# A change to a kernel

A Trainium2 kernel in raw Bass. Each change is traced through the code before it is run; then its result is given, and at the end why.

## The inputs

From the reference program:

~~~python
kernel_name = 'mk_perceiver_d1_seqx_r8_b33bd4'
~~~

The reference program's inputs, by name, type and shape:

~~~text
x: float32 [4, 128, 128]
ctx_1024: float32 [4, 2048, 128]
L0_xattn_w_q: float32 [128, 1024]
L0_xattn_w_k: float32 [128, 1024]
L0_xattn_w_v: float32 [128, 1024]
L0_xattn_w_o: float32 [1024, 128]
L0_attn_W_Q: float32 [8, 128, 16]
L0_attn_W_K: float32 [8, 128, 16]
L0_attn_W_V: float32 [8, 128, 16]
L0_attn_W_G: float32 [128, 128]
L0_attn_W_O: float32 [128, 128]
L0_attn_gn_weight: float32 [128]
L0_attn_gn_bias: float32 [128]
L0_ffn_q_nw: float32 [255, 128]
L0_ffn_q_nb: float32 [255]
L0_ffn_q_w1: float32 [256, 128, 16]
L0_ffn_q_b1: float32 [256, 16]
L0_ffn_q_w2: float32 [256, 16, 128]
L0_ffn_q_b2: float32 [256, 128]
L0_ffn_k_nw: float32 [255, 128]
L0_ffn_k_nb: float32 [255]
L0_ffn_k_w1: float32 [256, 128, 16]
L0_ffn_k_b1: float32 [256, 16]
L0_ffn_k_w2: float32 [256, 16, 128]
L0_ffn_k_b2: float32 [256, 128]
L0_ffn_v_nw: float32 [255, 128]
L0_ffn_v_nb: float32 [255]
L0_ffn_v_w1: float32 [256, 128, 16]
L0_ffn_v_b1: float32 [256, 16]
L0_ffn_v_w2: float32 [256, 16, 128]
L0_ffn_v_b2: float32 [256, 128]
L0_ffn_f_nw: float32 [255, 128]
L0_ffn_f_nb: float32 [255]
L0_ffn_f_w1: float32 [256, 128, 16]
L0_ffn_f_b1: float32 [256, 16]
L0_ffn_f_w2: float32 [256, 16, 128]
L0_ffn_f_b2: float32 [256, 128]
~~~

## The kernel

This version passes the check below. Parts that the changes do not touch are left out, as marked.

~~~python
import concourse.bass as bass
from concourse import mybir
from contextlib import ExitStack
F32 = mybir.dt.float32
F32R = mybir.dt.float32r
BF16 = mybir.dt.bfloat16
I32 = mybir.dt.int32
ALU = mybir.AluOpType
ACT = mybir.ActivationFunctionType
AXX = mybir.AxisListType.X
P = 128
D = 128
B = 4
NK = 2048
H, DH = 16, 64
HEADS = B * H
PAIRS = HEADS // 2
PPB = H // 2
KT = NK // P
CH = 4
KPC = KT // CH
RH, RE = 8, 16
LEAVES, NODES, DEPTH, LW = 256, 255, 8, 16
NCH = LEAVES // P
W1 = D * LW
UP_ROW = W1 + LW
DOWN_ROW = W1 + D
EPS = 1e-5
QSCALE = DH ** -0.5
FSCALE = D ** -0.5
PE_AT = dict(of="PE", xn1_t=42, qk=43, vg=44, score0=45, score1=46, yv=47, gated_t=50, wo=51, xf_t=53.5,
             logits=54, logits_v=56, paths=55, path_v=57, qk_t=66, att=67.5, attp_t=68, attv=71, y_t=72, logits_f=73,
             path_f=73.5)
ACT_AT = dict(of="ACT", xn1_t=43, vg=45, square=48, gated_t=51, xf_t=54, down0=62, down1=64, down2=68, qk_t=67,
              att=68, attp_t=69, y_t=72, gelu=82, load_exp=83, down3=84)
DVE_AT = dict(of="DVE", x1=41, xn1=42, rope=44, silu=45, decay0=46, decay1=47, norm=49, x2=52, xf=53, turns=55, turns_v=57, pick=56,
              pick_v=58, hid0=61, hid1=62, hid2=67, out0=65, out1=66, attmax=68, y=72, turns_f=73,
              pick_f=74, hid3=81)
POOL_AT = dict(of="Pool", root1=41, rope=44, mask_q=44, gain=47, gate=49, root2=52, gather_up01=56, gather_up2=58,
               gather_down01=56, up0=59, up1=60, relu0=61, weigh0=61, up2=65, relu1=62, gather_down2=63, weigh1=62,
               fold0=64, relu2=66, fold1=64, weigh2=66, fold2=67, out2=67, res=72, gather3=74, up3=77, weigh3=85, fold3=86,
               out3=86)
BEFORE_LAST_AT = {
    ("PE", "qk_t"): 72, ("PE", "att"): 73.5, ("PE", "v_half"): 73, ("PE", "v_rest"): 76, ("PE", "attp_t"): 76, ("PE", "attv"): 79, ("PE", "y_t"): 80,
    ("PE", "logits_f"): 81, ("PE", "path_f"): 82,
    ("ACT", "qk_t"): 73, ("ACT", "att"): 76, ("ACT", "attp_t"): 77, ("ACT", "v_sum_copy"): 78, ("ACT", "y_t"): 81, ("ACT", "gelu"): 105,
    ("ACT", "down3"): 106,
    ("DVE", "attmax"): 75, ("DVE", "y"): 80, ("DVE", "turns_f"): 82, ("DVE", "pick_f"): 83, ("DVE", "hid3"): 100,
    ("Pool", "res"): 82, ("Pool", "gather3"): 83, ("Pool", "up3"): 1000, ("Pool", "weigh3"): 1000, ("Pool", "fold3"): 1000,
    ("Pool", "out3"): 1000,
    ("PE", "third_sum"): 107,
    ("DVE", "hid2"): 1000,
    ("DVE", "out0"): 1000,
    ("DVE", "out1"): 1000,
    ("DVE", "own3"): 1000,
    ("ACT", "down1"): 1000,
    ("ACT", "down2"): 66,
    ("ACT", "load_exp"): 1000,
    ("ACT", "third_copy"): 108,
    ("Pool", "gather_down2"): 63,
    ("Pool", "up2"): 63,
    ("Pool", "fold0"): 64,
    ("Pool", "fold1"): 65,
    ("Pool", "relu2"): 66,
    ("Pool", "weigh2"): 66,
    ("Pool", "fold2"): 1000,
    ("Pool", "out2"): 1000,
}
LAST_AT = {
    ("ACT", "load_exp"): 1000, ("PE", "xf_t"): 53,
    ("DVE", "gate"): 51, ("Pool", "mask_q"): 1000,
    ("PE", "vg"): 43, ("DVE", "silu"): 48, ("PE", "logits_v"): 54, ("PE", "path_v"): 55, ("DVE", "turns_v"): 55, ("DVE", "pick_v"): 56,
    ("Pool", "gather_up2"): 57, ("Pool", "gather_down01"): 56, ("Pool", "gather_down2"): 57,
    ("Pool", "up1"): 59, ("Pool", "weigh0"): 60, ("Pool", "weigh1"): 62, ("Pool", "up2"): 63, ("Pool", "weigh2"): 66,
    ("Pool", "up3"): 75, ("Pool", "weigh3"): 78,
    ("PE", "sum0"): 64, ("PE", "sum1"): 64, ("PE", "att"): 65, ("PE", "attp_t"): 67, ("PE", "sum2"): 66,
    ("PE", "attv"): 69, ("PE", "sum3"): 80,
    ("ACT", "qk_t"): 65, ("ACT", "att"): 67, ("ACT", "attp_t"): 68, ("ACT", "v_copy"): 69, ("ACT", "gelu"): 80, ("ACT", "down3"): 82, ("ACT", "out_copy"): 83,
    ("DVE", "out0"): 1000, ("DVE", "out1"): 1000, ("DVE", "hid2"): 65, ("DVE", "attmax"): 66,
    ("Pool", "relu1"): 63,
    ("Pool", "fold0"): 64,
    ("Pool", "fold1"): 66,
    ("Pool", "relu2"): 65,
    ("ACT", "down2"): 66,
    ("PE", "y_t"): 71,
    ("PE", "logits_f"): 72,
    ("PE", "path_f"): 73,
    ("ACT", "y_t"): 71,
    ("DVE", "y"): 67,
    ("DVE", "turns_f"): 72,
    ("PE", "sum2_rest"): 68,
    ("ACT", "down0"): 62,
    ("ACT", "down1"): 63,
    ("ACT", "load_gelu"): 72,
    ("ACT", "more2"): 67,
    ("ACT", "last2"): 68,
    ("DVE", "hid0"): 60,
    ("DVE", "hid1"): 62,
    ("DVE", "own3"): 82,
}
LAST = max(int(u) for t in (PE_AT, ACT_AT, DVE_AT, POOL_AT) for u in t.values() if u != t["of"])
SLOTS = H * (B - 1) + LAST // 2 + 1
WARM = {("logits_f", B - 2): 2, ("path_f", B - 2): 1, ("gated_t", B - 1): 4, ("xf_t", B - 1): 12}
WARM_THIRD, WARM_LAST, WARM_BLOCKS = 18, 3, 5
def steps_at(table, slot, place):
    moved = {B - 2: BEFORE_LAST_AT, B - 1: LAST_AT}
    out = []
    for b in range(B):
        own = {k: u for (engine, k), u in moved.get(b, {}).items() if engine == table["of"]}
        out += [(k, b) for k, u in (table | own).items() if k != "of" and 2 * H * b + u == 2 * slot + place]
    return out
def shares(b, t):
    if b == B - 1:
        return ((0, 10, 0), (7, 10, 0), (7, 10, 0), (8, 8, 4))[t]
    return (0, LW, 0) if (b, t) == (B - 2, 3) else (LW, LW // 2, 0)
def query_pair(slot):
    return (slot + 2) // 2 if slot % 2 == 0 and (slot + 2) // 2 < PAIRS else None
def o_pair(slot):
    return (slot - 5) // 2 if slot % 2 and 0 <= (slot - 5) // 2 < PAIRS else None
def wqk_pair(slot):
    return (slot + 3) // 2 if slot % 2 and (slot + 3) // 2 < PPB else None
DRAIN = [
    [("T", HEADS - 2, 0), ("T", HEADS - 2, 1), ("T", HEADS - 1, 0), ("T", HEADS - 1, 1), ("T", HEADS - 2, 2),
     ("T", HEADS - 2, 3), ("X", HEADS + 1, 0), ("T", HEADS - 1, 2), ("T", HEADS - 1, 3)],
    [("X", HEADS + 3, 0)],
]
def ring_items(slot):
    if slot >= HEADS:
        return DRAIN[slot - HEADS] if slot - HEADS < len(DRAIN) else []
    out = [("T", slot - 2, g) for g in range(CH)] if slot >= 2 else []
    if any(pair(slot) is not None for pair in (query_pair, o_pair, wqk_pair)):
        out.append(("X", slot, 0))
    return out
VALUE_PE = {0: ["turn0"], 1: ["join0", "turn1"], 2: ["join1", "turn2"], 3: ["join2"], 4: ["queries"], 6: ["turn3"], 8: ["join3"]}
VALUE_ACT = VALUE_PE | {0: [], 1: ["turn0", "join0", "turn1"]}
FIRST_WARM = 9
VALUE_IN_AV = ("turn0", "turn1", "join1")
BIAS_SLOT, WAYS_SLOT = 18, 20
FIRST_BLOCKS, MORE_BLOCKS = 4, 8
RING, BY_DVE, BY_ACT = {}, {}, {}
for _slot in range(SLOTS):
    for _item in ring_items(_slot):
        RING[_item] = len(RING)
        if _item[0] == "T" or query_pair(_item[1]) is not None or o_pair(_item[1]) is not None:
            BY_DVE[_item] = len(BY_DVE) + 1
        if _item[0] == "X" and wqk_pair(_item[1]) is not None:
            BY_ACT[_item] = len(BY_ACT) + 1
RING_ORDER = list(RING)
def program(nc, x, ctx_rows, ctx_t, wq_t, wk_t, w_v, w_o, w_small, xpos, decay, head_mask, gn_wb, node_w,
            node_b, up_rows, down_rows, leaf_ids, ident_in, out):
    es = ExitStack()
    with es:
        def sb(name, shape, dt=F32):
            return es.enter_context(nc.sbuf_tensor(name, shape, dt))
        def pb(name, shape):
            return es.enter_context(nc.psum_tensor(name, shape, F32))
        def sem(name):
            return es.enter_context(nc.semaphore(name))
        stage = sb("stage", [P, CH, 512])
        ct_hi, ct_lo = sb("ct_hi", [P, NK], F32R), sb("ct_lo", [P, NK], F32R)
        c_hi, c_lo = sb("c_hi", [P, KT, D], F32R), sb("c_lo", [P, KT, D], F32R)
        prob = sb("prob", [P, 2, NK])
        pt_hi = sb("pt_hi", [P, 3, KT // 2, 2 * P], F32R)
        pt_lo = sb("pt_lo", [P, 3, KT // 2, 2 * P], F32R)
        q_hi, q_lo = sb("q_hi", [P, 2, 2 * P], F32R), sb("q_lo", [P, 2, 2 * P], F32R)
        w_room = sb("w_room", [P, 2, DOWN_ROW])
        wqk, wvo = (w_room[:, i, 0:H * D].rearrange("p (h d) -> p h d", h=H) for i in range(2))
        x_sb = sb("x_sb", [P, B, D])
        xn_t = sb("xn_t", [P, B, P])
        av_sb = sb("av_sb", [P, 2 * P])
        chunk_max = sb("chunk_max", [P, 2, 2])
        neg_max = sb("neg_max", [P, HEADS])
        sums = sb("sums", [P, HEADS, 2])
        sum_all = sb("sum_all", [P, HEADS])
        rsum = sb("rsum", [P, HEADS])
        ident = sb("ident", [P, P])
        wsm = sb("wsm", [P, 7, D])
        xp = sb("xp", [P, 4, P])
        dec = sb("dec", [P, RH, P])
        hmask = sb("hmask", [P, RH])
        gn = sb("gn", [P, 2, D])
        nw = sb("nw", [P, 4, LEAVES])
        nb = sb("nb", [P, NCH, 4])
        ways = sb("ways", [P, NCH, LEAVES], BF16)
        lid = sb("lid", [P, 2, LEAVES // 2])
        st6 = sb("st6", [P, B, 6])
        mv = sb("mv", [P, B, 2])
        var = sb("var", [P, RH])
        rstd = sb("rstd", [P, RH])
        half = sb("half", [P, 2, RH])
        x2, xf, y = sb("x2", [P, D]), sb("xf", [P, D]), sb("y", [P, D])
        xn1_sb, tr_sb = sb("xn1_sb", [P, D]), sb("tr_sb", [P, 2, P])
        qk_ab, qk_x = sb("qk_ab", [P, 4, P]), sb("qk_x", [P, 2, P])
        qk_a, qk_b = qk_ab[:, 0:2, :], qk_ab[:, 2:4, :]
        v_sb, silu = sb("v_sb", [P, D]), sb("silu", [P, D])
        qmask = sb("qmask", [P, RH, P])
        sm = qmask
        gsq = sb("gsq", [P, RH])
        yc, ysq, gate, gated = (qk_ab[:, i, :] for i in range(4))
        gain, shift = sb("gain", [P, D]), qk_x[:, 0, :]
        right = sb("right", [P, 3, NCH, P], BF16)
        hit = sb("hit", [P, 3, LEAVES], BF16)
        chosen = sb("chosen", [P, 4])
        idx = sb("idx", [P, 4], I32)
        leaf = [sb("leaf0", [P, UP_ROW])] + [sb(f"leaf{i}", [P, DOWN_ROW]) for i in (1, 2, 3)] + [sb("leaf4", [P, UP_ROW])]
        prob_room = prob[:].rearrange("p a k -> p (a k)")
        wo = leaf[2][0:DH, 0:H * D].rearrange("p (h n) -> p h n", h=H)
        wv = leaf[3][:, 0:H * DH]
        wv_t = leaf[3][0:DH, H * DH:H * DH + 4 * D].rearrange("p (h n) -> p h n", h=4)
        nb_rows = leaf[4][0:4, 0:LEAVES]
        way_t = leaf[1][:, 0:NCH * LEAVES].rearrange("p (c n) -> p c n", c=NCH)
        tier = leaf[1][:, NCH * LEAVES:NCH * LEAVES + P]
        tally = leaf[1][:, NCH * LEAVES + P:NCH * LEAVES + P + NCH]
        wq_rows, wk_rows = (leaf[i][0:DH, 0:H * D].rearrange("p (h d) -> p h d", h=H) for i in (0, 1))
        def by_head(w):
            return w.rearrange("(h p) d -> p h d", p=DH)
        def by_key_tile(chunk):
            return chunk.rearrange("p (k d) -> p k d", d=D)
        def up_rows_at(b, t):
            return leaf[(0, 1, 4, 0 if b == B - 1 else 2)[t]][:, 0:UP_ROW]
        def down_rows_at(b, t):
            if b == B - 1 and t < 3:
                return (prob_room[:, 0:DOWN_ROW], w_room[:, 0, :], w_room[:, 1, :])[t]
            return leaf[(2, 3, 1, 1 if b == B - 1 else 3)[t]][:]
        hid = sb("hid", [P, 4, LW])
        spare = sb("spare", [P, B])
        tree = sb("tree", [P, 4, D])
        att_nm, att_sum, att_r = sb("att_nm", [P, 1]), sb("att_sum", [P, 1]), sb("att_r", [P, 1])
        normed = [xn1_sb[:]] * (B - 1) + [stage[:, 0, 2 * P:3 * P]]
        transposed = [tr_sb[:]] * (B - 1) + [stage[:, 0, 0:2 * P].rearrange("p (a b) -> p a b", a=2)]
        room = sb("res", [P, D])
        res = [room[:]] * (B - 1) + [stage[:, 1, 0:D]]
        xft_room = stage[:, 1, 2 * D:3 * D]
        ys = [y[:]] * (B - 1) + [stage[:, 1, D:2 * D]]
        done = tree[:, 3, :]
        ps_s = pb("ps_s", [P, NK])
        ps_ring = pb("ps_ring", [P, 2, 512])
        ps_av = pb("ps_av", [P, 512])
        ps_m = pb("ps_m", [P, 512])
        ps_rest = [ps_m[:]] * (B - 1) + [ps_s[:, 0:512]]
        xf_ps, y_ps, hid_ps = ps_av[:, 0:D], ps_av[:, D:2 * D], ps_ring[:, 0, 0:4 * LW].rearrange("p (t l) -> p t l", t=4)
        def logits_at(b, t):
            if b == B - 1 and t < 3:
                o = (0, 512, 1536)[t]
                return ps_s[:, o:o + NCH * P]
            return ps_rest[b][:, LEAVES * (t % 2):LEAVES * (t % 2 + 1)]
        def sum_at(t):
            o = (0, P, 512, 1024)[t]
            return ps_s[:, o:o + P]
        def paths_at(b, t):
            if b == B - 1 and t < 3:
                return (ps_s[:, 1024:1024 + LEAVES], ps_ring[:, 0, 0:LEAVES], ps_s[:, NK - LEAVES:NK])[t]
            o = LEAVES * (0, 1, 1, 0)[t]
            return ps_rest[b][:, o:o + LEAVES]
        names = """
            ld_x ld_x_rest ld_ident ld_wqk ld_wqk_next warm_ready ld_st0 ld_st1 ld_st2 ld_st3 ld_wv ld_wo ld_rest got_up0 got_up1 got_up2
            got_up3 got_down0 got_down1 got_down2 got_down3 ct_hi_ready c_hi_ready ct_split_dve stored
            var_ready rstd_ready eg_plus gate_ready xn_ready xnt_done xnt_ready ld_wqk_rest wqk_done wqk_ready
            q0_done q0_ready ct_split c_split s_done negmax_ready exp_done ring_filled ring_free
            ring_taken block_ready own_ready third_blocks third_sum sum_done v_copied ap_scaled v_weighed v_summed roped root_ready gain_ready scaled group_root ysq_ready wv_centred qmask_last hi_done av_done av_taken dve_link pool_link wv_turned wvt_ready wvo_done wvo_ready xn1_ready xn1t_done
            xn1t_ready gatedt_ready xft_ready qkt_ready apt_ready yt_ready qk_done qk_copied
            qkx_ready qmask_ready vg_done v_ready eg_ready silu_ready rsum_ready sc_done
            sm_ready y_done gated_ready gatedt_done wo_done xf_ready xft_done lg_done turned
            walked picked nb_turned nb_ready ways_built tally_ready ways_turned ways_ready up_ready hid_ready h_ready h_last relu_done xf_copied res_ready v_out_ready gelu_done weighed down_ready leaf_taken ff_pre
            xl_ready idx_ready qkt_done at_done nm_ready ap_ready apt_done yv_done y_ready
            yt_done out_ready""".split()
        S = {n: sem(n) for n in names}
        block = es.enter_context(nc.Block())
        def keys_split(b, c):
            if b == 0:
                return S["ct_split_dve" if c % 2 else "ct_split"], c // 2 + 1
            return S["ct_split"], CH * b + c + 1 - CH // 2
        def part(pair, kt):
            return (0, kt) if kt < KT // 2 else (1 + pair % 2, kt - KT // 2)
        def halved(b, t):
            return t != 2
        def h_done(b, t):
            if t == 3:
                return S["gelu_done"], b + 1
            if b == B - 1:
                return S["h_last"], t + 1
            return (S["relu_done"], 2 * b + t) if t else (S["h_ready"], b + 1)
        def by_tree(b, t):
            return 3 * b + (t + 1 if b == B - 1 else max(t, 1))
        def variances(b, i):
            return 3 + 3 * b + i
        def value_room(k):
            return ps_av[:] if k in VALUE_IN_AV else ps_m[:]
        def vg_at(b):
            return ps_s[:, 512:1024] if b == B - 1 else ps_m[:]
        def score_at(b, second):
            return ps_s[:, 1024 + 512 * second:1536 + 512 * second] if b == B - 1 else ps_m[:]
        def y_at(b):
            return ps_av[:, 0:P] if b == B - 1 else ps_m[:, 0:P]
        def masked_queries(engine, second):
            hs = slice(4 * second, 4 * second + 4)
            q = qk_x[:, 0:1, :].to_broadcast([P, 4, P])
            own_rows = hmask[:, hs].rearrange("p (h o) -> p h o", o=1).to_broadcast([P, 4, P])
            return engine.tensor_tensor(qmask[:, hs, :], q, own_rows, ALU.mult)
        def store(sp, b):
            sp.wait_ge(S["out_ready"], b + 1)
            sp.dma_start(out[b], done).then_inc(S["stored"], 16)
        @block.sync
        def _(sp):
            def load_ct(i):
                b, c = i // CH, i % CH
                if b:
                    sp.wait_ge(S["c_split"], CH * (b - 1) + c + 1)
                sp.dma_start(stage[:, c, :], ctx_t[b, :, 512 * c:512 * (c + 1)]).then_inc(S[f"ld_st{c}"], 16)
            def load_c(i):
                b, c = i // CH, i % CH
                sp.wait_ge(*keys_split(b, c))
                rows = ctx_rows[b, 512 * c:512 * (c + 1), :]
                sp.dma_start(by_key_tile(stage[:, c, :]), rows.rearrange("(k p) d -> p k d", p=P))\
                    .then_inc(S[f"ld_st{c}"], 16)
# ... lines 316 to 345 left out
        def _(pe):
            def mm(o, l, r, start=True, stop=True):
                return nc.tensor.matmul(o, l, r, start=start, stop=stop)
            def ring_slot(item):
                i = RING[item]
                if i >= 2:
                    before = RING_ORDER[i - 2]
                    if before in BY_DVE:
                        pe.wait_ge(S["ring_free"], BY_DVE[before])
                    if before in BY_ACT:
                        pe.wait_ge(S["ring_taken"], BY_ACT[before])
                return ps_ring[:, i % 2, :]
            def warm(count):
                for i in range(count):
                    mm(ps_ring[:, 1, :], ways[:, 0, 0:P], ways[:].rearrange("p c n -> p (c n)"))
            def node_logits(b, t, x_t):
                o = logits_at(b, t)
                for c in range(NCH):
                    last = mm(o[:, P * c:P * (c + 1)], nw[:, t, P * c:P * (c + 1)], x_t)
                return last
            def tree_paths(b, t):
                for c in range(NCH):
                    last = mm(paths_at(b, t), right[:, t % 3, c, :], ways[:, c, :], c == 0, c == NCH - 1)
                return last
            def leaf_sum(t, pieces=None):
                rows, n = down_rows_at(B - 1, t), shares(B - 1, t)[1]
                o = sum_at(t)
                def add(block, first=False, last=False):
                    return mm(o, block, ident[:], first, last) if t < 2 else mm(o, ident[:], block, first, last)
                def by_act(first, end):
                    for l in range(first, end):
                        pe.wait_ge(S["block_ready"], 10 * t + l + 1)
                        last = add(rows[:, D * l:D * (l + 1)], False, t < 3 and l == n - 1)
                    return last
# ... lines 380 to 389 left out
                if pieces in (None, 1):
                    if t == 3:
                        by_act(n // 2, n)
                    pe.wait_ge(S["down_ready"], 2 * (B - 1) + t + 1)
                    for l in range(n, LW - shares(B - 1, t)[2]):
                        add(rows[:, D * l:D * (l + 1)])
                    if t == 3:
                        pe.wait_ge(S["own_ready"], 1)
                        for l in range(LW - shares(B - 1, t)[2], LW):
                            last = add(rows[:, D * l:D * (l + 1)], False, l == LW - 1)
                    else:
                        last = by_act(n // 2, n)
                    last.then_inc(S["sum_done"], 1)
            def value_sum(by_pool):
                rows, o = down_rows_at(B - 2, 2), ps_av[:, 2 * P:3 * P]
                if by_pool:
# ... lines 406 to 408 left out
                    pe.wait_ge(S["v_weighed"], 1)
                    for l in range(LW // 2, LW):
                        mm(o, ident[:], rows[:, D * l:D * (l + 1)], False, False)
                else:
                    pe.wait_ge(S["weighed"], 4 * (B - 2) + 3)
                    for l in range(LW // 2):
                        last = mm(o, ident[:], rows[:, D * l:D * (l + 1)], False, l == LW // 2 - 1)
                    last.then_inc(S["v_summed"], 1)
            def third_sum():
                rows, o = down_rows_at(B - 2, 3), ps_m[:, 2 * P:3 * P]
                pe.wait_ge(S["res_ready"], B - 1)
                mm(o, ident[:], res[B - 2], True, False)
                warm(WARM_THIRD)
                pe.wait_ge(S["got_down3"], 16 * (B - 1))
                mm(o, ident[:], rows[:, W1:DOWN_ROW], False, False)
                for l in range(shares(B - 2, 3)[1]):
                    pe.wait_ge(S["third_blocks"], l + 1)
                    last = mm(o, ident[:], rows[:, D * l:D * (l + 1)], False, l == shares(B - 2, 3)[1] - 1)
                last.then_inc(S["third_sum"], 1)
            def turn_ways():
                pe.wait_ge(S["nb_ready"], 1)
                pe.wait_ge(S["tally_ready"], 1)
                for c in range(NCH):
                    for half_no in range(NCH):
                        at = P * (NCH * c + half_no)
                        last = nc.tensor.transpose(ps_m[:, at:at + P], way_t[:, half_no, P * c:P * (c + 1)], ident[:])
                last.then_inc(S["ways_turned"], 1)
            def turn_biases():
                pe.wait_ge(S["ld_rest"], 16 * 8)
                pe.wait_ge(S["wvo_ready"], 4)
                pe.wait_ge(S["ways_built"], 1)
                for c in range(NCH):
                    last = nc.tensor.transpose(ps_m[:, 4 * c:4 * c + 4], nb_rows[:, P * c:P * (c + 1)], ident[0:4, 0:4])
                last.then_inc(S["nb_turned"], 1)
            def rest(k, b):
# ... lines 444 to 469 left out
                elif k in ("score0", "score1"):
                    second = int(k == "score1")
                    if b == B - 1 and not second:
                        pe.wait_ge(S["qmask_last"], 1)
# ... lines 474 to 524 left out
                elif k in ("sum0", "sum1", "sum3"):
                    leaf_sum(int(k[3]))
                elif k == "sum2":
                    leaf_sum(2, 0)
# ... lines 529 to 581 left out
            def transposes(n, g):
                pe.wait_ge(S["exp_done"], 2 * n + g // 2 + 1)
                o = ring_slot(("T", n, g))
                for i in range(KPC):
                    k = (KPC * g + i) * P
                    last = nc.tensor.transpose(o[:, i * P:(i + 1) * P], prob[:, n % 2, k:k + P], ident[:])
                last.then_inc(S["ring_filled"], 1)
            def context_half(pair, half_no):
                b = pair // PPB
                pe.wait_ge(S["ring_free"], BY_DVE[("T", 2 * pair + 1, 2 * half_no + 1)])
                if pair % PPB == 0:
                    pe.wait_ge(S["c_split"], CH * b + 2 * (half_no + 1))
                if half_no == 0 and pair >= 1:
                    pe.wait_ge(S["av_taken"], pair)
                context_quarter(pair, 2 * half_no)
                context_quarter(pair, 2 * half_no + 1).then_inc(S["av_done"], 1)
            def context_quarter(pair, quarter):
                for kt in range(KPC * quarter, KPC * (quarter + 1)):
                    pp, row = part(pair, kt)
                    first, end = kt == 0, kt == KT - 1
                    mm(ps_av[:, 0:2 * P], c_hi[:, kt, :], pt_hi[:, pp, row, :], first, False)
                    mm(ps_av[:, 0:2 * P], c_hi[:, kt, :], pt_lo[:, pp, row, :], False, False)
                    last = mm(ps_av[:, 0:2 * P], c_lo[:, kt, :], pt_hi[:, pp, row, :], False, end)
                return last
            def queries(pair, o):
                for j in range(2):
                    last = mm(o[:, j * P:(j + 1) * P], wqk[:, (2 * pair + j) % H, :], xn_t[:, pair // PPB, :])
                return last
            def outputs(pair, o):
                pe.wait_ge(S["av_taken"], pair + 1)
                for j in range(2):
                    last = mm(o[:, j * P:(j + 1) * P], av_sb[:, j * P:(j + 1) * P], wvo[:, (2 * pair + j) % H, :])
                return last
# ... lines 615 to 637 left out
            def wqk_products(pair, o):
                for j in range(2):
                    last = mm(o[:, j * D:(j + 1) * D], wq_rows[:, 2 * pair + j, :], wk_rows[:, 2 * pair + j, :])
                return last
            def value_products(k):
                if k == "queries":
# ... lines 644 to 648 left out
                    return
                i = int(k[4])
                o = value_room(k)
                if k[:4] == "turn":
# ... lines 653 to 742 left out
        def _(act):
            def rest(k, b):
# ... lines 745 to 771 left out
                    o = vg_at(b)
                    nc.scalar.copy(v_sb[:], o[:, 0:P]).then_inc(S["v_ready"], 1)
                    nc.scalar.copy(gate, o[:, P:2 * P])
                    nc.scalar.activation(silu[:], o[:, P:2 * P], ACT.Exp, scale=-1.0).then_inc(S["eg_ready"], 1)
                    act.wait_ge(S["eg_ready"], b + 1)
                    nc.scalar.add(silu[:], silu[:], 1.0).then_inc(S["eg_plus"], 1)
                elif k == "square":
                    act.wait_ge(S["y_done"], b + 1)
                    nc.scalar.square(ysq, y_at(b)).then_inc(S["ysq_ready"], 1)
                elif k == "gated_t":
                    act.wait_ge(S["gatedt_done"], b + 1)
                    nc.scalar.copy(tr[:, 1, :], m[:, P:2 * P]).then_inc(S["gatedt_ready"], 1)
                elif k == "xf_t":
                    act.wait_ge(S["xft_done"], b + 1)
                    nc.scalar.copy(xft_room if b == B - 1 else tr[:, 0, :], m[:, 0:P]).then_inc(S["xft_ready"], 1)
                    if b == B - 1:
                        nc.scalar.copy(xf_ps, xf[:]).then_inc(S["xf_copied"], 1)
                elif k == "qk_t":
                    if b == B - 1:
                        act.wait_ge(S["sum_done"], 2)
                    else:
                        act.wait_ge(S["qkt_done"], b + 1)
                    nc.scalar.copy(tr.rearrange("p a b -> p (a b)"), m[:, 0:2 * P])\
                        .then_inc(S["qkt_ready"], 1)
                elif k == "att":
                    act.wait_ge(S["nm_ready"], b + 1)
                    nc.scalar.activation(xn1, m[:, 2 * P:3 * P], ACT.Exp, bias=att_nm[:], scale=FSCALE,
                                         accum_out=att_sum[:]).then_inc(S["ap_ready"], 1)
                elif k == "attp_t":
                    act.wait_ge(S["apt_done"], b + 1)
                    nc.scalar.copy(tr[:, 0, :], m[:, 3 * P:4 * P]).then_inc(S["apt_ready"], 1)
                elif k == "y_t":
                    act.wait_ge(S["yt_done"], b + 1)
                    nc.scalar.copy(tr[:, 1, :], m[:, P:2 * P]).then_inc(S["yt_ready"], 1)
                    if b == B - 1:
                        act.wait_ge(S["yv_done"], b + 1)
                        nc.scalar.copy(ys[b], y_ps).then_inc(S["y_ready"], 1)
                elif k == "gelu":
                    if b < B - 1:
                        act.wait_ge(S["hid_ready"], 3 * b + 3)
                    else:
                        act.wait_ge(S["ff_pre"], 1)
                    nc.scalar.activation(hid[:, 3, :], hid[:, 3, :], ACT.Gelu).then_inc(S["gelu_done"], 1)
            def down_part(b, t, first, end):
                if first == 0:
                    act.wait_ge(*h_done(b, t))
                    act.wait_ge(S[f"got_down{t}"], 16 * (b + 1))
                w = down_rows_at(b, t)
                for l in range(first, end):
                    last = nc.scalar.activation(w[:, D * l:D * (l + 1)], w[:, D * l:D * (l + 1)], ACT.Copy,
                                                scale=hid[:, t, l:l + 1])
                    if b == B - 1:
                        last.then_inc(S["block_ready"], 1)
                    elif (b, t) == (B - 2, 3):
                        last.then_inc(S["third_blocks"], 1)
                if end == shares(b, t)[1] and b < B - 1 and (b, t) != (B - 2, 3):
                    last.then_inc(S["weighed"], 1)
            def upper_pt(n, g):
                i = RING[("T", n, g)]
                act.wait_ge(S["ring_filled"], i + 1)
                pp, row = part(n // 2, KPC * g)
                nc.scalar.copy(pt_hi[:, pp, row:row + KPC, P * (n % 2):P * (n % 2 + 1)],
                               ps_ring[:, i % 2, :].rearrange("p (k q) -> p k q", k=KPC)).then_inc(S["hi_done"], 1)
            def take_context(pair):
                act.wait_ge(S["av_done"], 2 * pair + 2)
                nc.scalar.copy(av_sb[:], ps_av[:, 0:2 * P]).then_inc(S["av_taken"], 1)
            def upper_ct(i):
                b, c = i // CH, i % CH
                act.wait_ge(S[f"ld_st{c}"], 16 * (2 * b + 1))
                if b:
                    act.wait_ge(S["s_done"], CH * (H * b - 1) + c + 1)
                nc.scalar.copy(ct_hi[:, 512 * c:512 * (c + 1)], stage[:, c, :]).then_inc(S["ct_hi_ready"], 1)
            def upper_c(i):
                b, c = i // CH, i % CH
                act.wait_ge(S[f"ld_st{c}"], 16 * (2 * b + 2))
                if b:
                    act.wait_ge(S["av_done"], 2 * PPB * b - 1 + c // 2)
                nc.scalar.copy(c_hi[:, KPC * c:KPC * (c + 1), :], by_key_tile(stage[:, c, :]))\
                    .then_inc(S["c_hi_ready"], 1)
            act.dma_start(wq_rows[:, 0:2, :], by_head(wq_t)[:, 0:2, :]).then_inc(S["ld_wqk"], 16)
            act.dma_start(ident[:], ident_in).then_inc(S["ld_ident"], 16)
            act.dma_start(wq_rows[:, 2:4, :], by_head(wq_t)[:, 2:4, :]).then_inc(S["ld_wqk_next"], 16)
            act.dma_start(wk_rows[:, 2:4, :], by_head(wk_t)[:, 2:4, :]).then_inc(S["ld_wqk_next"], 16)
            def wqk_scaled(first, count, src):
                return nc.scalar.activation(wqk[:, first:first + count, :], src.rearrange("p (h d) -> p h d", d=D),
                                            ACT.Copy, scale=QSCALE)
            def value_copy(k):
                if k == "queries":
                    act.wait_ge(S["xnt_done"], 2)
                    nc.scalar.copy(xn_t[:, 1:B, :].rearrange("p b t -> p (b t)"), ps_m[:, P:B * P])\
                        .then_inc(S["xnt_ready"], 1)
                    return
                i = int(k[4])
                o = value_room(k)
                if k[:4] == "turn":
                    act.wait_ge(S["wv_turned"], i + 1)
                    nc.scalar.copy(wv_t.rearrange("p h n -> p (h n)"), o[0:DH, :])\
                        .then_inc(S["wvt_ready"], 1)
                else:
                    act.wait_ge(S["wvo_done"], i + 1)
                    nc.scalar.copy(wvo[:, 4 * i:4 * i + 4, :].rearrange("p h n -> p (h n)"), o)\
                        .then_inc(S["wvo_ready"], 1)
            act.wait_ge(S["wqk_done"], 1)
            wqk_scaled(0, 2, ps_av[:, 0:2 * D]).then_inc(S["wqk_ready"], 1)
            upper_ct(0)
            act.wait_ge(S["q0_done"], 1)
            nc.scalar.copy(q_hi[:, 0, :], ps_m[:, 2 * P:4 * P]).then_inc(S["hi_done"], 1)
            for c in range(1, CH):
                upper_ct(c)
            act.wait_ge(S["wqk_done"], 2)
            wqk_scaled(2, 2, ps_m[:, 0:2 * D]).then_inc(S["wqk_ready"], 1)
            for s in range(SLOTS):
                n = s - 1
                if s % H == 0 and 0 < s // H < B:
                    upper_ct(CH * (s // H) + 2)
                    upper_ct(CH * (s // H) + 3)
                if 0 <= n < HEADS:
                    act.wait_ge(S["negmax_ready"], n + 1)
                    for e in range(2):
                        nc.scalar.activation(prob[:, n % 2, 1024 * e:1024 * (e + 1)],
                                             ps_s[:, 1024 * e:1024 * (e + 1)], ACT.Exp,
                                             bias=neg_max[:, n:n + 1], accum_out=sums[:, n, e:e + 1])\
                            .then_inc(S["exp_done"], 1)
                if s and (query_pair(s - 1) is not None or wqk_pair(s - 1) is not None):
                    i = RING[("X", s - 1, 0)]
                    act.wait_ge(S["ring_filled"], i + 1)
                    if query_pair(s - 1) is not None:
                        nc.scalar.copy(q_hi[:, query_pair(s - 1) % 2, :], ps_ring[:, i % 2, 0:2 * P])\
                            .then_inc(S["hi_done"], 1)
                    if wqk_pair(s - 1) is not None:
                        wqk_scaled(2 * wqk_pair(s - 1), 2, ps_ring[:, i % 2, 2 * P:4 * P]).then_inc(S["ring_taken"], 1)
                if s % 2 and 5 <= s < HEADS:
                    take_context((s - 5) // 2)
                if s == HEADS:
                    for item in RING_ORDER[RING[("T", HEADS - 2, 0)]:]:
                        if item == ("T", HEADS - 1, 1):
                            take_context(PAIRS - 2)
                        if item[0] == "T":
                            upper_pt(item[1], item[2])
                        if item == ("T", HEADS - 2, 0):
                            down_part(B - 2, 1, 0, 2)
                        if item == ("T", HEADS - 2, 1):
                            down_part(B - 2, 1, 2, 4)
                        if item == ("T", HEADS - 1, 0):
                            down_part(B - 2, 1, 4, 8)
                if s == HEADS + 1:
                    take_context(PAIRS - 1)
                for g in range(CH):
                    for k, b in steps_at(ACT_AT, s, 0):
                        if k[:4] == "down" and s < HEADS and g in (1, 2):
                            down_part(b, int(k[4]), 2 * (g == 2), LW // 2 if g == 2 else 2)
                    if 2 <= s < HEADS:
                        upper_pt(s - 2, g)
                    if g == 1:
                        for k, b in steps_at(ACT_AT, s, 0):
                            if k[:4] == "down" and s >= HEADS:
                                down_part(b, int(k[4]), 0, FIRST_BLOCKS if k == "down2" and b == B - 1 else shares(b, int(k[4]))[1])
                            elif k == "more2":
                                down_part(b, 2, FIRST_BLOCKS, MORE_BLOCKS)
                            elif k == "last2":
                                down_part(b, 2, MORE_BLOCKS, shares(b, 2)[1])
                            else:
                                rest(k, b)
                    entry = s // H
                    if s % H == H - 1 and entry + 1 < B and g == 1:
                        upper_ct(CH * (entry + 1))
                        upper_ct(CH * (entry + 1) + 1)
                    if s % H == 2 and entry < B and g < 2:
                        upper_c(CH * entry + g)
                    if s % H == 3 and entry < B and g < 2:
                        upper_c(CH * entry + 2 + g)
                for k, b in steps_at(ACT_AT, s, 1):
                    if k[:4] == "down":
                        down_part(b, int(k[4]), 0, FIRST_BLOCKS if k == "down2" and b == B - 1 else shares(b, int(k[4]))[1])
                    elif k == "more2":
                        down_part(b, 2, FIRST_BLOCKS, MORE_BLOCKS)
                    elif k == "last2":
                        down_part(b, 2, MORE_BLOCKS, shares(b, 2)[1])
                    else:
                        rest(k, b)
                for k in VALUE_ACT.get(s, ()):
                    value_copy(k)
                if s == BIAS_SLOT:
                    act.wait_ge(S["nb_turned"], 1)
                    nc.scalar.activation(nb[:].rearrange("p c t -> p (c t)"), ps_m[:, 0:4 * NCH], ACT.Copy, scale=-1.0)\
                        .then_inc(S["nb_ready"], 1)
                if s == WAYS_SLOT:
                    act.wait_ge(S["ways_turned"], 1)
                    nc.scalar.copy(ways[:].rearrange("p c (e k) -> p c e k", e=2),
                                   ps_m[:].rearrange("p (c k e) -> p c e k", c=NCH, e=2)).then_inc(S["ways_ready"], 1)
        @block.vector
        def _(dve):
            links = [0]
            his = [0]
            def link(ins):
                links[0] += 1
                ins.then_inc(S["dve_link"], 1)
                dve.wait_ge(S["dve_link"], links[0])
            def tt(o, a, b_, op):
                return nc.vector.tensor_tensor(o, a, b_, op)
            def statistics(src):
                link(nc.vector.bn_stats(st6[:, 0, :], src))
                link(nc.vector.bn_aggr(mv[:, 0, :], st6[:, 0, :]))
            def normalised(dst, src, column):
                return nc.vector.tensor_scalar(dst, src, mv[:, 0, 0:1], rstd[:, column:column + 1],
                                               ALU.subtract, ALU.mult)
            def turns(b, t, count, m):
                lg = m.rearrange("p (t c n) -> p t c n", t=count, c=NCH)
                o, bias = right[:, t % 3:t % 3 + count], nb[:].rearrange("p c (t o) -> p t c o", o=1)[:, t:t + count]
                return tt(o, bias.to_broadcast([P, count, NCH, P]), lg, ALU.is_lt)
            def pick(b, t):
                dve.wait_ge(S["walked"], by_tree(b, t))
                return nc.vector.scalar_tensor_tensor(hit[:, t % 3], paths_at(b, t), -0.5, lid[:].rearrange("p e k -> p (e k)"),
                                                      ALU.is_gt, ALU.mult, accum_out=chosen[:, t:t + 1])\
                    .then_inc(S["picked"], 1)
            def first_product(t):
                n = shares(B - 1, t)[0]
                w = up_rows_at(B - 1, t)[:, D * n:W1].rearrange("p (l d) -> p l d", d=D)
                src = (xf_ps if t < 3 else y_ps).rearrange("p (o d) -> p o d", o=1).to_broadcast([P, LW - n, D])
                dve.wait_ge(S[f"got_up{t}"], 16 * B)
                if t < 3:
                    dve.wait_ge(S["xf_copied"], 1)
                else:
                    dve.wait_ge(S["yv_done"], B)
                link(tt(w, w, src, ALU.mult))
            def own_blocks(b):
                rows, own = down_rows_at(b, 3), shares(b, 3)[2]
                dve.wait_ge(S["got_down3"], 16 * (b + 1))
                dve.wait_ge(*h_done(b, 3))
                w = rows[:, D * (LW - own):W1].rearrange("p (l d) -> p l d", d=D)
                h = hid[:, 3, LW - own:LW].rearrange("p (l o) -> p l o", o=1).to_broadcast([P, own, D])
                tt(w, w, h, ALU.mult).then_inc(S["own_ready"], 1)
            def hidden_layer(b, t):
                rows = up_rows_at(b, t)
                w = rows[:, 0:W1].rearrange("p (l d) -> p l d", l=LW)
                n = shares(b, t)[0]
                if (b, t) == (B - 2, 3):
                    src = y[:].rearrange("p (o d) -> p o d", o=1).to_broadcast([P, LW, D])
                    dve.wait_ge(S["got_up3"], 16 * (b + 1))
                    link(tt(w, w, src, ALU.mult))
                    link(nc.vector.reduce_sum(hid[:, 3, :], w, axis=AXX))
                    tt(hid[:, 3, :], hid[:, 3, :], rows[:, W1:UP_ROW], ALU.add).then_inc(S["hid_ready"], 1)
                    return
                if b < B - 1:
                    dve.wait_ge(S["up_ready"], 4 * b + t + 1)
                    w = w[:, :, 0:D // 2] if halved(b, t) else w
                    if t:
                        nc.vector.reduce_sum(hid[:, t, :], w, axis=AXX).then_inc(S["hid_ready"], 1)
                        return
                    link(nc.vector.reduce_sum(hid[:, t, :], w, axis=AXX))
                    nc.vector.tensor_scalar_max(hid[:, t, :], hid[:, t, :], 0.0).then_inc(S["h_ready"], 1)
                    return
                first_product(t)
                link(nc.vector.reduce_sum(hid_ps[:, t, n:LW], w[:, n:LW, :], axis=AXX))
                if n:
                    dve.wait_ge(S["up_ready"], 4 * b + t - 1)
                    link(nc.vector.reduce_sum(hid_ps[:, t, 0:n], w[:, 0:n, :], axis=AXX))
                if t < 3:
                    link(tt(hid_ps[:, t, :], hid_ps[:, t, :], rows[:, W1:UP_ROW], ALU.add))
                    nc.vector.tensor_scalar_max(hid[:, t, :], hid_ps[:, t, :], 0.0).then_inc(S["h_last"], 1)
                else:
                    dve.wait_ge(S["third_blocks"], shares(B - 2, 3)[1])
                    tt(hid[:, t, :], hid_ps[:, t, :], rows[:, W1:UP_ROW], ALU.add).then_inc(S["ff_pre"], 1)
            def leaf_output(b, t):
                rows = down_rows_at(b, t)
                dve.wait_ge(S["down_ready"], 2 * b + t + 1)
                by_channel = rows[:, 3 * W1 // 4:DOWN_ROW].rearrange("p (l d) -> p d l", d=D)
                nc.vector.reduce_sum(tree[:, t, :], by_channel, axis=AXX).then_inc(S["leaf_taken"], 1)
            def groups(ap):
                return ap.rearrange("p (h v) -> p h v", h=RH)
            def rest(k, b):
                m, tr, xn1 = ps_rest[b], transposed[b], normed[b]
                if k == "x1":
                    dve.wait_ge(S["ring_free"], BY_DVE[("X", H * b + 2 * PPB + 3, 0)])
                    statistics(x_sb[:, b, :])
                    nc.vector.tensor_scalar_add(var[:, 0:1], mv[:, 0, 1:2], EPS).then_inc(S["var_ready"], 1)
                elif k == "xn1":
                    dve.wait_ge(S["root_ready"], 3 * b + 1)
                    if b == B - 1:
                        dve.wait_ge(S["c_split"], CH * B)
                    normalised(xn1, x_sb[:, b, :], 0).then_inc(S["xn1_ready"], 1)
                elif k == "rope":
                    dve.wait_ge(S["qk_done"], b + 1)
                    roped = tt(qk_ab[:].rearrange("p a b -> p (a b)"), m, xp[:].rearrange("p a b -> p (a b)"), ALU.mult)
                    roped.then_inc(S["roped"], 1)
                    if b == B - 1:
                        dve.wait_ge(S["roped"], b + 1)
                        tt(qk_x[:], qk_a, qk_b, ALU.add).then_inc(S["qkx_ready"], 1)
                        dve.wait_ge(S["qkx_ready"], b + 1)
                        masked_queries(nc.vector, 0).then_inc(S["qmask_last"], 1)
                        masked_queries(nc.vector, 1).then_inc(S["qmask_ready"], 1)
                elif k == "silu":
                    dve.wait_ge(S["eg_plus"], b + 1)
                    nc.vector.reciprocal(silu[:], silu[:]).then_inc(S["gate_ready"], 1)
                elif k in ("decay0", "decay1"):
                    second = int(k == "decay1")
                    dve.wait_ge(S["sc_done"], 2 * b + second + 1)
                    hs = slice(4 * second, 4 * second + 4)
                    tt(sm[:, hs, :], score_at(b, second).rearrange("p (h n) -> p h n", h=4), dec[:, hs, :], ALU.mult)\
                        .then_inc(S["sm_ready"], 1)
                elif k == "norm":
                    dve.wait_ge(S["ysq_ready"], b + 1)
                    link(nc.vector.reduce_sum(gsq[:], groups(ysq), axis=AXX))
                    nc.vector.tensor_scalar_add(var[:], gsq[:], EPS * RE).then_inc(S["var_ready"], 1)
                    dve.wait_ge(S["gain_ready"], b + 1)
                    tt(yc, y_at(b), gain[:], ALU.mult).then_inc(S["scaled"], 1)
                elif k == "gate":
                    bc = rstd[:].rearrange("p (h o) -> p h o", o=1).to_broadcast([P, RH, RE])
                    dve.wait_ge(S["group_root"], 1)
                    dve.wait_ge(S["scaled"], b + 1)
                    link(tt(groups(gated), groups(yc), bc, ALU.mult))
                    dve.wait_ge(S["silu_ready"], b + 1)
                    tt(gated, gated, shift, ALU.add).then_inc(S["gated_ready"], 1)
                elif k == "x2":
                    dve.wait_ge(S["wo_done"], b + 1)
                    if b >= 1:
                        dve.wait_ge(S["res_ready"], b)
                    link(tt(x2[:], m[:, 2 * P:3 * P], x_sb[:, b, :], ALU.add))
# ... lines 1090 to 1119 left out
                elif k[:3] == "hid":
                    hidden_layer(b, int(k[3]))
                elif k in ("out0", "out1"):
                    if b < B - 1:
                        leaf_output(b, int(k[3]))
                elif k == "own3":
                    own_blocks(b)
# ... lines 1127 to 1139 left out
            def first_statistics(first, end):
                for t in range(first, end):
                    links[0] += 1
                    nc.vector.bn_stats(st6[:, t, :], x_sb[:, t, :]).then_inc(S["dve_link"], 1)
                dve.wait_ge(S["dve_link"], links[0])
                for t in range(first, end):
                    links[0] += 1
                    nc.vector.bn_aggr(mv[:, t, :], st6[:, t, :]).then_inc(S["dve_link"], 1)
                dve.wait_ge(S["dve_link"], links[0])
                nc.vector.tensor_scalar_add(var[:, first:end], mv[:, first:end, 1], EPS).then_inc(S["var_ready"], 1)
            def first_norms(first, end):
                for t in range(first, end):
                    last = nc.vector.tensor_scalar(qmask[:, t, :], x_sb[:, t, :], mv[:, t, 0:1], rstd[:, t:t + 1],
                                                   ALU.subtract, ALU.mult)
                last.then_inc(S["xn_ready"], 1)
# ... lines 1155 to 1167 left out
            def lower(n, g):
                i = RING[("T", n, g)]
                his[0] += 1
                dve.wait_ge(S["hi_done"], his[0])
                pp, row = part(n // 2, KPC * g)
                at = (slice(None), pp, slice(row, row + KPC), slice(P * (n % 2), P * (n % 2 + 1)))
                tt(pt_lo[at], ps_ring[:, i % 2, :].rearrange("p (k q) -> p k q", k=KPC), pt_hi[at].bitcast(F32),
                   ALU.subtract).then_inc(S["ring_free"], 1)
            def max_half(n, e):
                dve.wait_ge(S["s_done"], CH * n + 2 * e + 2)
                links[0] += 1
                nc.vector.reduce_max(chunk_max[:, n % 2, e:e + 1], ps_s[:, 1024 * e:1024 * (e + 1)], axis=AXX)\
                    .then_inc(S["dve_link"], 1)
            def centre_values():
                dve.wait_ge(S["ld_rest"], 16 * 8)
                w = wsm[:, 4, :]
                link(nc.vector.reduce_sum(gsq[:], groups(w), axis=AXX))
                link(nc.vector.tensor_scalar_mul(gsq[:], gsq[:], 1.0 / RE))
                mean = gsq[:].rearrange("p (h o) -> p h o", o=1).to_broadcast([P, RH, RE])
                link(tt(groups(w), groups(w), mean, ALU.subtract))
                nc.vector.tensor_scalar_mul(gn[:, 0, :], gn[:, 0, :], RE ** 0.5).then_inc(S["wv_centred"], 1)
            def tally_ways():
                dve.wait_ge(S["ways_built"], 1)
                link(nc.vector.reduce_sum(tally, way_t[:, :, 0:NODES], axis=AXX))
                nc.vector.tensor_scalar(way_t[:, :, NODES], tally, -0.5, -0.5 * DEPTH, ALU.mult, ALU.add)\
                    .then_inc(S["tally_ready"], 1)
# ... lines 1194 to 1206 left out
            def weights(pair):
                two = slice(2 * pair, 2 * pair + 2)
                dve.wait_ge(S["exp_done"], 4 * pair + 4)
                link(nc.vector.reduce_sum(sum_all[:, two], sums[:, two, :], axis=AXX))
                nc.vector.reciprocal(rsum[:, two], sum_all[:, two]).then_inc(S["rsum_ready"], 1)
# ... lines 1212 to 1268 left out
        def _(pool):
            links = [0]
            def link(ins):
                links[0] += 1
                ins.then_inc(S["pool_link"], 1)
                pool.wait_ge(S["pool_link"], links[0])
            def root(column, n, src, sign=-1):
                return nc.gpsimd.tensor_tensor(rstd[:, column:column + n], src, half[:, int(sign > 0), 0:n], ALU.pow)
            def split_ct(i):
                c = i % CH
                o = slice(512 * c, 512 * (c + 1))
                pool.wait_ge(S["ct_hi_ready"], i + 1)
                nc.gpsimd.tensor_tensor(ct_lo[:, o], stage[:, i % CH, :], ct_hi[:, o].bitcast(F32), ALU.subtract)\
                    .then_inc(S["ct_split"], 1)
            def split_c(i):
                c = i % CH
                o = slice(KPC * c, KPC * (c + 1))
                pool.wait_ge(S["c_hi_ready"], i + 1)
                nc.gpsimd.tensor_tensor(c_lo[:, o, :], by_key_tile(stage[:, c, :]), c_hi[:, o, :].bitcast(F32),
                                        ALU.subtract)\
                    .then_inc(S["c_split"], 1)
            def gather_up(b, t):
                nc.gpsimd.indirect_dma_start(
                    out=up_rows_at(b, t), out_offset=None, in_=up_rows[t],
                    in_offset=bass.IndirectOffsetOnAxis(ap=idx[:, t:t + 1], axis=0),
                ).then_inc(S[f"got_up{t}"], 16)
            def gather_down(b, t):
                nc.gpsimd.indirect_dma_start(
                    out=down_rows_at(b, t), out_offset=None, in_=down_rows[t],
                    in_offset=bass.IndirectOffsetOnAxis(ap=idx[:, t:t + 1], axis=0),
                ).then_inc(S[f"got_down{t}"], 16)
            def up(b, t):
                n = shares(b, t)[0]
                src = (xf[:] if t < 3 else ys[b]).rearrange("p (o d) -> p o d", o=1).to_broadcast([P, n, D])
                pool.wait_ge(S[f"got_up{t}"], 16 * (b + 1))
# ... lines 1304 to 1314 left out
            def relu(b, t):
                pool.wait_ge(S["hid_ready"], 3 * b + t)
                nc.gpsimd.tensor_scalar_max(hid[:, t, :], hid[:, t, :], 0.0).then_inc(S["relu_done"], 1)
            def weigh(b, t):
                _, lo, others = shares(b, t)
                hi = LW - others
                pool.wait_ge(*h_done(b, t))
                pool.wait_ge(S[f"got_down{t}"], 16 * (b + 1))
# ... lines 1323 to 1358 left out
            def gather(b, t):
                pool.wait_ge(S["picked"], 4 * b + t + 1)
                nc.gpsimd.tensor_copy(idx[:, t:t + 1], chosen[:, t:t + 1]).then_inc(S["idx_ready"], 1)
                pool.wait_ge(S["idx_ready"], 4 * b + t + 1)
                gather_up(b, t)
# ... lines 1364 to 1379 left out
            def rest(k, b):
# ... lines 1381 to 1449 left out
                elif k[:4] == "relu":
                    if b < B - 1 and k != "relu0":
                        relu(b, int(k[4]))
                elif k[:5] == "weigh":
                    if (b, k) != (B - 2, "weigh3"):
                        weigh(b, int(k[5]))
                elif k in ("out2", "out3"):
                    if b < B - 1 and (b, k) != (B - 2, "out3"):
                        deep_fold(b, int(k[3]))
                elif k[:4] == "fold":
                    if b < B - 1 and (b, k) != (B - 2, "fold3"):
                        fold(b, int(k[4]))
                elif k[:2] == "up":
                    if (b, k) not in ((B - 2, "up3"), (B - 1, "up0")):
                        up(b, int(k[2]))
            nc.gpsimd.memset(ways[:], 1.0).then_inc(S["warm_ready"], 1)
            nc.gpsimd.memset(nw[:, :, NODES:LEAVES], 0.0)
# ... lines 1467 to 1495 left out
def _xpos_tables(np):
# ... lines 1497 to 1504 left out
    sign = np.tile(np.array([-1.0, 1.0], f), half)
    out = []
    for trig, sg in ((cos, None), (sin, sign)):
        for sc in (scale, (f(1.0) / scale).astype(f)):
            t = np.repeat((trig * sc).astype(f), 2, axis=-1)
            t = t if sg is None else t * sg[None, :]
            out.append(np.tile(t.T, (RH, 1)))
    return np.ascontiguousarray(np.stack(out, 1).astype(f))
def _decay(np):
    f = np.float32
    lo, hi = np.log(1.0 / 32.0), np.log(1.0 / 512.0)
    gam = (f(1.0) - np.exp(np.linspace(lo, hi, RH).astype(f)).astype(f)).astype(f)
    n, m = np.arange(P)[None, :], np.arange(P)[:, None]
    e = (n - m).astype(f)[None] * np.log(gam).astype(f)[:, None, None]
    d = np.where((n >= m)[None], np.exp(np.minimum(e, 0)), 0.0).astype(f)
    return np.ascontiguousarray(d.transpose(1, 0, 2))
def kernel(**inputs):
# ... lines 1522 to 1531 left out
    def rows(t, n):
        w = g[f"L0_ffn_{t}_w{n}"]
        w = (w.transpose(0, 2, 1) if n == 1 else w).reshape(LEAVES, W1)
        return np.concatenate([w, g[f"L0_ffn_{t}_b{n}"]], 1)
# ... lines 1536 to 1558 left out
    ap = {k[:-5]: nc.dram_tensor(k, v.shape, mb.dt.from_np(v.dtype), kind="ExternalInput").ap()
          for k, v in arrays.items()}
    out = nc.dram_tensor("out_dram", (B, P, D), mb.dt.float32, kind="ExternalOutput").ap()
# ... lines 1562 to 1566 left out
~~~

## The check

Each version is built for the chip and then run in the instruction-level simulator with its race detector on. The run must end, and the outputs must be finite and agree with the reference within bounds. A version can fail by a data race, a semaphore race, a deadlock, NaN or inf, wrong values, a read of memory that it has not written, or a refusal by the build. The simulator fills memory that was never written with NaN and refuses most reads of bytes that still belong to an earlier tile.

## Change 1, to the kernel above

~~~diff
--- before.py
+++ after.py
@@ -936,7 +936,7 @@
                     if s % H == H - 1 and entry + 1 < B and g == 1:
                         upper_ct(CH * (entry + 1))
                         upper_ct(CH * (entry + 1) + 1)
-                    if s % H == 2 and entry < B and g < 2:
+                    if s % H == (1 if entry else 2) and entry < B and g < 2:
                         upper_c(CH * entry + g)
                     if s % H == 3 and entry < B and g < 2:
                         upper_c(CH * entry + 2 + g)
~~~

### Trace

1. One hunk, in the ACT slot loop. The condition for `upper_c(CH * entry + g)` becomes `s % H == (1 if entry else 2)`. For entry 0 it stays at slot 2. For entries 1, 2 and 3 it moves from slots 18, 34, 50 to slots 17, 33, 49, still at g = 0 and g = 1. Touched: `c_hi` tiles of chunks 0 and 1, `stage[:, 0:2]`, waits on `ld_st0`, `ld_st1` and `av_done`, increment of `c_hi_ready`.

2. Order of the `upper_c` calls. Slot 17 gives i = 4, 5; slot 19 gives i = 6, 7 from the untouched `s % H == 3` line. The sequence 0,1,2,3,4,5,6,7 is kept, so `split_c(i)` on Pool, which waits for `c_hi_ready` at i + 1, still counts the same chunks. No call is lost or doubled: at slot 18 the test compares 2 with 1 and is false.

3. Does the stage data arrive in time? `upper_c(4)` has b = 1, c = 0 and waits for `ld_st0` at 16 * 4 = 64. `load_c(4)` waits for `keys_split(1, 0)`, that is `ct_split` >= 4 + 0 + 1 - 2 = 3. `upper_ct(4)` is issued at slot 15 with g == 1 (`s % H == H - 1`), earlier on ACT, and needs only `s_done` >= 4 * 15 + 1 = 61 (head 15's scores). Pool's `split_ct(4)` follows from `ct_hi_ready`. The rest of the SP and Pool order is left out, but nothing on this leg needs a later ACT instruction that is visible.

4. The overwrite guard is `act.wait_ge(S["av_done"], 2 * PPB * b - 1 + c // 2)`. With PPB = 8, b = 1, c = 0 or 1, the value is 15. The printed increment is the one that ends `context_half`, two per pair. Pairs 0 to 6 supply 14, so the fifteenth is `context_half(7, 0)`. The guard therefore protects `c_hi` chunks 0 and 1 from the last pair of entry 0, and no race on `c_hi` follows from the move. The question becomes whether 15 can be reached while ACT stands at slot 17, g = 0.

5. What `context_half(7, 0)` needs: `pe.wait_ge(S["ring_free"], BY_DVE[("T", 2 * pair + 1, 2 * half_no + 1)])`, here `("T", 15, 1)`. It also waits for `av_taken` >= 7, i.e. `take_context(6)`, which ACT does at s = 2 * 6 + 5 = 17, before the g loop. That second wait closes.

6. `ring_free` for `("T", 15, 1)` is posted by DVE's `lower(15, 1)`, which first does `dve.wait_ge(S["hi_done"], his[0])`. The matching `hi_done` is posted by ACT's `upper_pt(15, 1)`, which writes the `pt_hi` that `lower` reads. `upper_pt(s - 2, g)` with n = 15 is at s = 17, g = 1. The only other place that calls it is `s == HEADS`, for heads 62 and 63.

7. ACT order in slot 17: exponentials of head 16; the query copy from X of slot 16 (`query_pair(16)` = 9); `take_context(6)`; g = 0: `upper_pt(15, 0)`, then the new `upper_c(4)`; only after that g = 1: `upper_pt(15, 1)`. ACT's queue is strict FIFO, and the wait stands in its stream ahead of `upper_pt(15, 1)`.

8. Could `hi_done` reach the needed value some other way? By then ACT has posted the initial query copy, all T items through (15, 0), and the query copies through X of slot 16. In `RING` the next T item is (15, 1), so its count is exactly one above. The query-side `lower` is left out, but a smaller count would let DVE read `pt_hi` before it is written, in the passing version as well, which the race detector would refuse.

9. The circle: ACT `upper_c(4)` waits for `av_done` 15; PE `context_half(7, 0)` waits for `ring_free` of (15, 1); DVE `lower(15, 1)` waits for `hi_done` of `upper_pt(15, 1)`; ACT holds that behind `upper_c(4)`. Before the change `upper_c(4)` came at slot 18, g = 0, after all four `upper_pt(15, g)` calls, so the circle was open.

10. Entry 0 first trip: slot 2, b = 0, no `av_done` wait; unchanged. Middle and last entries: at slot 33 the target is 31, from `context_half(15, 0)` needing `upper_pt(31, 1)`, also later in that slot; slot 49 likewise with 47. They would stop the same way, had slot 17 been passed. The PE slot loop is left out, but no placement of `context_half` there removes its own printed wait.

11. Weighing: values and memory order are guarded, so no race or wrong value is met first. The circular wait is on fixed in-order streams and holds on every schedule, at slot 17. The forecast is a deadlock.

Verdict before the run: it deadlocks (chance of passing: 2 in 100).

### Result

The version deadlocked.

~~~text
DeadlockException: Deadlock detected!
simulate(): machine quiescent with 33 timeline(s) still parked — deadlock:
  core 0 I-1300: parked on SemWait { wait: SyncWait { sync_type: semaphore, id: 143, ant_name: Some("ring_free"), wait_mode: sem_ge_imm, wait_value: Some(77), wait_reg: None }, receive_overhead_ns: 29 }
  core 0 I-5364: parked on SemWait { wait: SyncWait { sync_type: semaphore, id: 163, ant_name: Some("av_done"), wait_mode: sem_ge_imm, wait_value: Some(15), wait_reg: None }, receive_overhead_ns: 8 }
  core 0 I-6688: parked on SemWait { wait: SyncWait { sync_type: semaphore, id: 162, ant_name: Some("hi_done"), wait_mode: sem_ge_imm, wait_value: Some(72), wait_reg: None }, receive_overhead_ns: 7 }
[cut]
~~~

## Trying a fix

Step 9's circle: `ring_free` 77 is `BY_DVE[("T", 15, 1)]`, `hi_done` 72 belongs to `lower(15, 1)`, and `av_done` 15 is `upper_c(4)`. The message is cut. Slots 33 and 49 need the same cure: issue both copies after the slot's `upper_pt` calls and place-1 steps.

~~~diff
--- before.py
+++ after.py
@@ -937,5 +937,5 @@
                         upper_ct(CH * (entry + 1))
                         upper_ct(CH * (entry + 1) + 1)
-                    if s % H == (1 if entry else 2) and entry < B and g < 2:
+                    if s == 2 and g < 2:
                         upper_c(CH * entry + g)
                     if s % H == 3 and entry < B and g < 2:
@@ -950,4 +950,7 @@
                     else:
                         rest(k, b)
+                if s % H == 1 and 0 < s // H < B:
+                    upper_c(CH * (s // H))
+                    upper_c(CH * (s // H) + 1)
                 for k in VALUE_ACT.get(s, ()):
                     value_copy(k)
~~~

At the end of slots 17, 33 and 49 ACT has posted every `hi_done` that the first half needs, so `av_done` can advance; order and counts of `upper_c` stay. The single first-half `pt_hi` buffer implies that `context_half(7, 0)` precedes `transposes(16, 0)` on PE. The remaining risk is the left-out PE loop: a score of head 18 ahead of that half would need ACT's next exponential and deadlock again. A pass is likely. Chance of passing: 83 in 100.

The patched version passed the check.

The run confirms that the copies of chunks 0 and 1 can close slots 17, 33 and 49; it was not run on a chip. The left-out PE loop, over which the forecast could only infer an order, did not reopen the circle. The patch cures the fault and keeps the move ahead of slot 18, but gives up the place at g = 0 and 1. The two hunks were tested together only.

## Why change 1 failed

An in-order engine cannot wait for a count whose producer needs an instruction that the same engine issues later. The rule comes from the code's waits and in-order engine streams. Before the change, all four `upper_pt(15, g)` calls stood ahead of the wait. The Trainium skill's PSUM page gives strict FIFO for ScalarE and VectorE, so the same waits would hang a chip (not run there).

The trace in hindsight. The trace's forecast was right and its cause is the real one. Steps 7 and 9 decided it.

Step 8 argued "its count is exactly one above" with the query-side `lower` left out; the parked wait bears that out. Step 3 is wrong that `upper_ct(4)` "needs only" `s_done` at 61: the printed call first waits for `ld_st0` at 48. The `load_ct(4)` behind that count waits for `c_split` at 1, which follows from `upper_c(0)` in slot 2, so no later ACT instruction is needed in the printed lines and the verdict stands. Step 10 was right that the left-out PE loop cannot remove the printed wait. The message leaves open whether PE is parked in `context_half(7, 0)` or in `ring_slot(("T", 15, 3))`, which waits for the same count; either holds back the fifteenth `av_done`.

The same stop at slots 33 and 49 follows from the code; no run reached it in the failing form. The patched version passes with the copies at the end of all three slots.

To carry over. When a call containing a wait moves earlier in one engine's in-order stream, or other work moves behind such a wait, trace who posts the awaited count, and check that none of the posts that the count needs depends, directly or through other engines, on an instruction that this stream now issues after the wait.
